# A change to a kernel

A Trainium2 kernel in Tile for eight cores. Each change is traced through the code before it is run; then its result is given, and at the end why.

## The inputs

From the reference program:

~~~python
kernel_name = 'mk_recurrent_d1_jaxref_r8_f07194'
_drawn_inputs = setup_float32
def setup_float32(seed: int=0):
    np.random.seed(seed)
    _w = jnp.asarray
    def _L0_attn_setup():
        import jax, jax.numpy as jnp
        import numpy as np
        key = jax.random.key(0)
        ks = jax.random.split(key, 5)
        B, S, D = (1, 512, 256)
        H, Dh = (16, 128)
        scale = 1.0 / np.sqrt(D).astype(np.float32)
        return {'x': jax.random.normal(ks[0], (B, S, D), dtype=jnp.float32), 'W_K': jax.random.normal(ks[1], (H, Dh, D), dtype=jnp.float32) * scale, 'W_Q': jax.random.normal(ks[2], (H, Dh, D), dtype=jnp.float32) * scale, 'W_V': jax.random.normal(ks[3], (H, Dh, D), dtype=jnp.float32) * scale, 'W_O': jax.random.normal(ks[4], (D, H * Dh), dtype=jnp.float32) * scale}
    _L0_attn_in = _L0_attn_setup()
    def _L0_ffn_setup():
        import jax, jax.numpy as jnp
        import numpy as np
        B_, S, D = (4, 512, 256)
        OUT = 256
        E, R = (8, 16)
        ALPHA = 32.0
        SCALING = ALPHA / R
        key = jax.random.key(0)
        ks = jax.random.split(key, 6)
        x = jax.random.normal(ks[0], (B_, S, D), dtype=jnp.float32)
        W_base = jax.random.normal(ks[1], (OUT, D), dtype=jnp.float32) * D ** (-0.5)
        b_base = jax.random.normal(ks[2], (OUT,), dtype=jnp.float32) * 0.01
        router_W = jax.random.normal(ks[3], (E, D), dtype=jnp.float32) * D ** (-0.5)
        A = jax.random.normal(ks[4], (E, R, D), dtype=jnp.float32) * D ** (-0.5)
        Bw = jax.random.normal(ks[5], (E, OUT, R), dtype=jnp.float32) * 0.02
        return {'x': x, 'W_base': W_base, 'b_base': b_base, 'router_W': router_W, 'A': A, 'Bw': Bw}
    _L0_ffn_in = _L0_ffn_setup()
    _d = {'L0_attn_x': _L0_attn_in['x'], 'L0_attn_W_K': _L0_attn_in['W_K'], 'L0_attn_W_Q': _L0_attn_in['W_Q'], 'L0_attn_W_V': _L0_attn_in['W_V'], 'L0_attn_W_O': _L0_attn_in['W_O'], 'L0_ffn_W_base': _L0_ffn_in['W_base'], 'L0_ffn_b_base': _L0_ffn_in['b_base'], 'L0_ffn_router_W': _L0_ffn_in['router_W'], 'L0_ffn_A': _L0_ffn_in['A'], 'L0_ffn_Bw': _L0_ffn_in['Bw']}
    _x0 = _d['L0_attn_x']
    _d['L0_attn_x'] = jax.random.normal(jax.random.fold_in(jax.random.key(0), 1), (1, 2048, 256), dtype=_x0.dtype)
    del _x0
    return _d
def setup_float32(seed=0):
    import zlib
    import numpy as np
    out = dict(_drawn_inputs(seed))
    spreads = {}
    factors = {'L0_ffn_b_base': 25.325}
    for name, (base, spread) in spreads.items():
        noise = np.random.default_rng([zlib.crc32(name.encode()), seed]).standard_normal(out[name].shape)
        drawn = base * np.exp(spread * noise) if base else spread * noise
        out[name] = jnp.asarray(drawn.astype(out[name].dtype))
    for name, factor in factors.items():
        out[name] = (out[name] * factor).astype(out[name].dtype)
    return out
def setup_inputs():
    return {k: jnp.asarray(v).astype(jnp.bfloat16) for k, v in setup_float32(0).items()}
~~~

## The kernel

This version passes the check below.

~~~python
from collections import deque
from concourse import mybir
import concourse.bass as bass
BF = mybir.dt.bfloat16
F32 = mybir.dt.float32
U32 = mybir.dt.uint32
AF = mybir.ActivationFunctionType
ALU = mybir.AluOpType
ET = mybir.EngineType
GROUPS = [list(range(8))]
EPS = 1e-5
SCALE = 1.0 / float(128.0 ** 0.5)
def input_shard_spec():
    return {}
def kernel(tc, ins, outs):
    nc = tc.nc
    x = ins["L0_attn_x"]
    wq_d, wk_d, wv_d, wo_d = (ins["L0_attn_W_" + n] for n in "QKVO")
    wb_d, bb_d = ins["L0_ffn_W_base"], ins["L0_ffn_b_base"]
    rw_d, a_d, bw_d = ins["L0_ffn_router_W"], ins["L0_ffn_A"], ins["L0_ffn_Bw"]
    out = outs[0]
    pid = nc.sync.partition_id()
    pair = pid // 2
    half = pid % 2
    quad = pid // 4
    quarter = pid % 4
    with (
        tc.sbuf_pool(name="const", bufs=1) as cp,
        tc.sbuf_pool(name="work", bufs=2) as wp,
        tc.sbuf_pool(name="xnp", bufs=4) as xnp,
        tc.sbuf_pool(name="pexp", bufs=8) as pxp,
        tc.psum_pool(name="ps_s", bufs=4) as ps_s,
        tc.psum_pool(name="ps_z", bufs=4) as ps_z,
        tc.manual_schedule(engines={ET.PE, ET.Activation, ET.DVE, ET.Pool, ET.SP}),
    ):
        def S(shape, dt):
            return ps_s.tile(shape, dt, name="s")
        def Z(shape, dt):
            return ps_z.tile(shape, dt, name="z")
        M = S
        xu = []
        for u in range(8):
            t = cp.tile([128, 2, 256], BF, name=f"xu{u}")
            xu.append(t)
        def load_x(eng, u):
            eng.dma_start(out=xu[u][:], in_=x[0, u * 256:(u + 1) * 256, :].rearrange("(t p) d -> p t d", p=128))
        for u in range(4):
            load_x(nc.scalar, u)
        w_sb = {}
        for n, d in (("k", wk_d), ("q", wq_d), ("v", wv_d)):
            t = cp.tile([128, 2, 256], BF, name="w" + n)
            nc.sync.dma_start(out=t[:], in_=d[bass.ds(pid * 2, 2), :, :].rearrange("h p d -> p h d"))
            w_sb[n] = t
        for u in range(4, 8):
            load_x(nc.sync, u)
        xo = cp.tile([128, 4, 256], BF, name="xo")
        nc.sync.dma_start(out=xo[:, 0, :], in_=x[0, bass.ds(pid * 128, 128), :])
        nc.sync.dma_start(out=xo[:, 1, :], in_=x[0, bass.ds(pair * 128 + 1024, 128), :])
        nc.sync.dma_start(out=xo[:, 2, :], in_=x[0, bass.ds(quad * 128 + 1536, 128), :])
        nc.sync.dma_start(out=xo[:, 3, :], in_=x[0, bass.ds(quad * 128 + 1792, 128), :])
        wo_sb = cp.tile([128, 2, 256], BF, name="wo")
        nc.sync.dma_start(out=wo_sb[:], in_=wo_d[:, bass.ds(pid * 256, 256)].rearrange("(b p) f -> p b f", p=128))
        a_sb = cp.tile([128, 256], BF, name="a_sb")
        nc.sync.dma_start(out=a_sb[:], in_=a_d[:, :, :].rearrange("e r d -> (e r) d"))
        rw_sb = cp.tile([8, 256], BF, name="rw_sb")
        nc.sync.dma_start(out=rw_sb[:], in_=rw_d[:, :])
        wb_sb = cp.tile([128, 4, 256], BF, name="wb")
        nc.sync.dma_start(out=wb_sb[:, 0:2, :], in_=wb_d[:, :].rearrange("(b p) d -> p b d", p=128))
        nc.sync.dma_start(out=wb_sb[:, 2, :], in_=wb_d[bass.ds(half * 128, 128), :])
        nc.sync.dma_start(out=wb_sb[0:64, 3, :], in_=wb_d[bass.ds(quarter * 64, 64), :])
        bw_sb = cp.tile([128, 4, 8, 16], BF, name="bw_sb")
        for b in range(2):
            nc.sync.dma_start(out=bw_sb[:, b, :, :], in_=bw_d[:, b * 128:(b + 1) * 128, :].rearrange("e p r -> p e r"))
        nc.sync.dma_start(out=bw_sb[:, 2, :, :], in_=bw_d[:, bass.ds(half * 128, 128), :].rearrange("e p r -> p e r"))
        nc.sync.dma_start(out=bw_sb[0:64, 3, :, :], in_=bw_d[:, bass.ds(quarter * 64, 64), :].rearrange("e p r -> p e r"))
        bb_sb = cp.tile([1, 448], BF, name="bb_sb")
        nc.sync.dma_start(out=bb_sb[:, 0:256], in_=bb_d[:].unsqueeze(0))
        nc.sync.dma_start(out=bb_sb[:, 256:384], in_=bb_d[bass.ds(half * 128, 128)].unsqueeze(0))
        nc.sync.dma_start(out=bb_sb[:, 384:448], in_=bb_d[bass.ds(quarter * 64, 64)].unsqueeze(0))
        xr = cp.tile([128, 256], BF, name="xr")
        nc.sync.dma_start(out=xr[:, 0:128], in_=x[0, bass.ds(pair * 128 + 1024, 128), bass.ds(half * 128, 128)])
        nc.sync.dma_start(out=xr[:, 128:192], in_=x[0, bass.ds(quad * 128 + 1536, 128), bass.ds(quarter * 64, 64)])
        nc.sync.dma_start(out=xr[:, 192:256], in_=x[0, bass.ds(quad * 128 + 1792, 128), bass.ds(quarter * 64, 64)])
        ones_f = cp.tile([128, 512], BF, name="ones_f")
        nc.vector.memset(ones_f[:], 1.0)
        ident = cp.tile([128, 128], BF, name="ident")
        nc.gpsimd.affine_select(out=ident[:], in_=ones_f[:, 0:128], pattern=[[-1, 128]], compare_op=ALU.is_equal, fill=0.0,
                                base=0, channel_multiplier=1)
        mask2 = cp.tile([128, 2, 128], BF, name="mask2")
        for i in range(2):
            nc.gpsimd.affine_select(out=mask2[:, i, :], in_=ones_f[:, 0:128], pattern=[[1, 128]], compare_op=ALU.is_ge,
                                    fill=0.0, base=0, channel_multiplier=-1)
        eps_t = cp.tile([128, 1], F32, name="eps_t")
        nc.vector.memset(eps_t[:], EPS)
        iota8 = cp.tile([128, 8], F32, name="iota8")
        nc.gpsimd.iota(iota8[:], pattern=[[1, 8]], base=0, channel_multiplier=0, allow_small_or_imprecise_dtypes=True)
        warm = Z([128, 512], F32)
        for i in range(8):
            nc.tensor.matmul(warm[:], ones_f[:, 0:128], ones_f[:], start=True, stop=True)
        V = cp.tile([128, 16, 2, 129], BF, name="V")
        nc.vector.memset(V[:, :, :, 128:129], 1.0)
        xnT = cp.tile([128, 2, 2048], BF, name="xnT")
        kT = cp.tile([128, 2, 2048], BF, name="kT")
        qT = cp.tile([128, 2, 2048], BF, name="qT")
        rz_all = cp.tile([128, 32], F32, name="rz_all")
        def acopy(o, i):
            nc.scalar.activation(o, i, AF.Copy)
        def vcopy(o, i):
            nc.vector.tensor_copy(o, i)
        ln = {}
        def ln_alloc(key, n):
            st = wp.tile([128, n, 6], F32, name=f"st{n}")
            mv = cp.tile([128, n, 2], F32, name=f"mv{key}")
            sd = cp.tile([128, n], F32, name=f"sd{key}")
            r = cp.tile([128, n], F32, name=f"rstd{key}")
            ln[key] = (mv, sd, r, st)
        def ln_bn(key, xt, t):
            nc.vector.bn_stats(ln[key][3][:, t, :], xt[:, t, :])
        def ln_aggr(key, n):
            mv, sd, r, st = ln[key]
            for t in range(n):
                nc.vector.bn_aggr(mv[:, t, :], st[:, t, :])
        def ln_sd(key):
            mv, sd, r, st = ln[key]
            nc.scalar.activation(sd[:], mv[:, :, 1], AF.Sqrt, bias=eps_t[:, 0:1])
        def ln_stats(key, xt, n):
            ln_alloc(key, n)
            for t in range(n):
                ln_bn(key, xt, t)
            ln_aggr(key, n)
        def ln_rstd(key):
            nc.vector.reciprocal(ln[key][2][:], ln[key][1][:])
        xns = {}
        def ln_apply(u, engs):
            mv, _, r, _ = ln[u]
            xns[u] = xnp.tile([128, 2, 256], BF, name="xn")
            for t in range(2):
                e = nc.vector if engs[t] == "v" else nc.gpsimd
                e.tensor_scalar(out=xns[u][:, t, :], in0=xu[u][:, t, :], scalar1=mv[:, t, 0:1], scalar2=r[:, t:t + 1],
                                op0=ALU.subtract, op1=ALU.mult)
        def xpose(u):
            pt = S([128, 2, 256], BF)
            for t in range(2):
                for kb in range(2):
                    nc.tensor.transpose(pt[:, kb, t * 128:(t + 1) * 128], xns[u][:, t, kb * 128:(kb + 1) * 128], ident[:])
            acopy(xnT[:, :, u * 256:(u + 1) * 256], pt[:])
        wT = {}
        def wxpose(n, ev):
            pt = Z([128, 2, 2, 128], BF)
            for kb in range(2):
                for h in range(2):
                    nc.tensor.transpose(pt[:, kb, h, :], w_sb[n][:, h, kb * 128:(kb + 1) * 128], ident[:])
            t = cp.tile([128, 2, 2, 128], BF, name="wT" + n)
            ev(t[:], pt[:])
            wT[n] = t
        def proj_kq(u, n):
            us = slice(u * 256, (u + 1) * 256)
            pp = Z([128, 2, 256], F32)
            for h in range(2):
                for kb in range(2):
                    nc.tensor.matmul(pp[:, h, :], wT[n][:, kb, h, :], xnT[:, kb, us], start=(h == 0 and kb == 0),
                                     stop=(h == 1 and kb == 1), skip_group_check=True)
            acopy((kT if n == "k" else qT)[:, :, us], pp[:])
        def proj_v(u):
            pp = S([128, 2, 2, 128], F32)
            for t in range(2):
                tt = u * 2 + t
                for kb in range(2):
                    nc.tensor.matmul(pp[:, t, :, :], xnT[:, kb, tt * 128:(tt + 1) * 128], wT["v"][:, kb, :, :],
                                     start=(kb == 0 and t == 0), stop=(kb == 1 and t == 1), skip_group_check=True)
            vcopy(V[:, u * 2:u * 2 + 2, :, 0:128], pp[:])
        ln_stats(0, xu[0], 2)
        ln_sd(0)
        ln_alloc(1, 2)
        ln_bn(1, xu[1], 0)
        ln_rstd(0)
        ln_apply(0, "vv")
        ln_bn(1, xu[1], 1)
        ln_aggr(1, 2)
        wxpose("k", acopy)
        xpose(0)
        ln_sd(1)
        wxpose("q", acopy)
        wxpose("v", vcopy)
        ln_alloc(2, 2)
        ln_bn(2, xu[2], 0)
        ln_rstd(1)
        ln_apply(1, "vp")
        ln_bn(2, xu[2], 1)
        ln_aggr(2, 2)
        for u in range(8):
            if u + 1 < 8:
                xpose(u + 1)
            if u + 3 < 8:
                ln_stats(u + 3, xu[u + 3], 2)
            elif u == 5:
                ln_stats("o", xo, 4)
            if u == 0:
                ln_sd(2)
            if u + 2 < 8:
                ln_rstd(u + 2)
                ln_apply(u + 2, "vp")
            elif u == 6:
                ln_rstd("o")
            proj_kq(u, "k")
            if u + 3 < 8:
                ln_sd(u + 3)
            elif u == 5:
                ln_sd("o")
            proj_kq(u, "q")
            if u < 7:
                proj_v(u)
        wts = {}
        def t_wo():
            pt = M([128, 2, 256], BF)
            for h in range(2):
                for b in range(2):
                    nc.tensor.transpose(pt[:, h, b * 128:(b + 1) * 128], wo_sb[:, b, h * 128:(h + 1) * 128], ident[:])
            wts["wo"] = cp.tile([128, 2, 256], BF, name="woT")
            vcopy(wts["wo"][:], pt[:])
        def t_wb():
            pt = M([128, 2, 448], BF)
            for kb in range(2):
                for b in range(3):
                    nc.tensor.transpose(pt[:, kb, b * 128:(b + 1) * 128], wb_sb[:, b, kb * 128:(kb + 1) * 128], ident[:])
                nc.tensor.transpose(pt[:, kb, 384:448], wb_sb[0:64, 3, kb * 128:(kb + 1) * 128], ident[0:64, 0:64])
            wts["wb"] = cp.tile([128, 2, 448], BF, name="wbT")
            vcopy(wts["wb"][:], pt[:])
        def t_ar():
            pt = M([128, 2, 136], BF)
            for kb in range(2):
                nc.tensor.transpose(pt[:, kb, 0:128], a_sb[:, kb * 128:(kb + 1) * 128], ident[:])
                nc.tensor.transpose(pt[:, kb, 128:136], rw_sb[:, kb * 128:(kb + 1) * 128], ident[0:8, 0:8])
            wts["ar"] = cp.tile([128, 2, 136], BF, name="arT")
            vcopy(wts["ar"][:], pt[:])
        def t_bw():
            pt = M([128, 448], BF)
            nc.tensor.transpose(pt[:, 384:448], bw_sb[0:64, 3, :, :].rearrange("p e r -> p (e r)"), ident[0:64, 0:64])
            for b in range(3):
                nc.tensor.transpose(pt[:, b * 128:(b + 1) * 128], bw_sb[:, b, :, :].rearrange("p e r -> p (e r)"), ident[:])
            wts["bw"] = cp.tile([128, 448], BF, name="bwT")
            nc.vector.tensor_scalar(out=wts["bw"][:], in0=pt[:], scalar1=2.0, scalar2=None, op0=ALU.mult)
        gates = {}
        xhl = [cp.tile([128, 2, 256], BF, name=f"xhl{i}") for i in range(4)]
        def ffn_x(i):
            mvo, _, ro, _ = ln["o"]
            xf = wp.tile([128, 256], F32, name="xf")
            nc.gpsimd.tensor_scalar(out=xf[:], in0=xo[:, i, :], scalar1=mvo[:, i, 0:1], scalar2=ro[:, i:i + 1],
                                    op0=ALU.subtract, op1=ALU.mult)
            nc.gpsimd.tensor_copy(xhl[i][:, 0, :], xf[:])
            nc.gpsimd.tensor_tensor(out=xhl[i][:, 1, :], in0=xf[:], in1=xhl[i][:, 0, :], op=ALU.subtract)
        COLS = [(0, 256), (256, 128), (384, 64), (384, 64)]
        def ffn_tasks(i):
            st = {"x": xhl[i]}
            c0, n = COLS[i]
            def f1():
                pt = M([128, 2, 2, 128], BF)
                for l in range(2):
                    for kb in range(2):
                        nc.tensor.transpose(pt[:, l, kb, :], st["x"][:, l, kb * 128:(kb + 1) * 128], ident[:])
                st["xT"] = wp.tile([128, 2, 2, 128], BF, name="xoT")
                vcopy(st["xT"][:], pt[:])
            def f2():
                ph = M([128, 136], F32)
                arT, xT = wts["ar"], st["xT"]
                for kb in range(2):
                    nc.tensor.matmul(ph[:], xT[:, 0, kb, :], arT[:, kb, :], start=(kb == 0), stop=False, skip_group_check=True)
                for kb in range(2):
                    nc.tensor.matmul(ph[:, 128:136], xT[:, 1, kb, :], arT[:, kb, 128:136], start=False, stop=(kb == 1),
                                     skip_group_check=True)
                lg = wp.tile([128, 8], F32, name="lg")
                vcopy(lg[:], ph[:, 128:136])
                mx = wp.tile([128, 8], F32, name="mx")
                mi = wp.tile([128, 8], U32, name="mi")
                nc.vector.max_with_indices(mx[:], mi[:], lg[:])
                mif = wp.tile([128, 1], F32, name="mif")
                vcopy(mif[:], mi[:, 0:1])
                oh = wp.tile([128, 8], F32, name="oh")
                nc.vector.tensor_scalar(out=oh[:], in0=iota8[:], scalar1=mif[:, 0:1], scalar2=None, op0=ALU.is_equal)
                st["hm"] = wp.tile([128, 8, 16], BF, name="hm")
                nc.vector.tensor_tensor(out=st["hm"][:], in0=ph[:, 0:128].rearrange("p (e r) -> p e r", r=16),
                                        in1=oh[:].unsqueeze(2).to_broadcast([128, 8, 16]), op=ALU.mult)
            def f3():
                pt = M([128, 128], BF)
                nc.tensor.transpose(pt[:], st["hm"][:].rearrange("p e r -> p (e r)"), ident[:])
                st["hmT"] = wp.tile([128, 128], BF, name="hmT")
                vcopy(st["hmT"][:], pt[:])
            def f4():
                pb = M([128, n], F32)
                for kb in range(2):
                    nc.tensor.matmul(pb[:], st["xT"][:, 0, kb, :], wts["wb"][:, kb, c0:c0 + n], start=(kb == 0), stop=False)
                nc.tensor.matmul(pb[:], ones_f[0:1, 0:128], bb_sb[:, c0:c0 + n], start=False, stop=False)
                nc.tensor.matmul(pb[:], st["hmT"][:], wts["bw"][:, c0:c0 + n], start=False, stop=True)
                th = wp.tile([128, n], F32, name=f"th{n}")
                nc.scalar.activation(th[:], pb[:], AF.Tanh, scale=0.5)
                gates[i] = cp.tile([128, n], F32, name=f"gate{i}")
                nc.vector.scalar_tensor_tensor(out=gates[i][:], in0=th[:], scalar=1.0, in1=pb[:], op0=ALU.add, op1=ALU.mult)
            return [f1, f2, f3, f4]
        PT = [(0, 8), (8, 4), (12, 2), (14, 2)]
        part = [cp.tile([128, n, 256], BF, name=f"part{i}") for i, (_, n) in enumerate(PT)]
        bg = deque()
        cur = [0]
        def later(d, *fns, gap=2):
            base = cur[0] + d
            for i, f in enumerate(fns):
                bg.append((base + i * gap, f))
        def run_bg(limit=1):
            ready = [e for e in bg if e[0] <= cur[0]]
            for e in ready[:limit]:
                bg.remove(e)
                e[1]()
        def scores(s):
            qs, nq, h = s["qs"], s["nq"], s["h"]
            ps = S([128, 512], F32)
            p = pxp.tile([128, 512], BF, name="p")
            tot = 0
            for kt, off, q0 in s["tiles"]:
                n = nq - q0
                tot += n
                nc.tensor.matmul(ps[:, off:off + n], kT[:, h, kt * 128:(kt + 1) * 128], qT[:, h, qs + q0:qs + nq],
                                 start=(off == 0), stop=True, skip_group_check=True)
            nc.scalar.activation(p[:, 0:tot], ps[:, 0:tot], AF.Exp, scale=SCALE)
            s["p"] = p
        def mask(s):
            p = s["p"]
            if s["diag"]:
                w = 128 * len(s["tiles"])
                nc.vector.tensor_tensor(out=p[:, 0:w], in0=p[:, 0:w], in1=mask2[:].rearrange("p a b -> p (a b)")[:, 0:w],
                                        op=ALU.mult)
        zt = {}
        started = set()
        def av(s):
            qs, nq, h, p = s["qs"], s["nq"], s["h"], s["p"]
            for zi in range(nq // 256):
                key = (qs, h, zi)
                if s["first"]:
                    zt[key] = Z([128, 2, 129], F32)
                z = zt[key]
                todo = [(kt, off, q0, j) for kt, off, q0 in s["tiles"] for j in (2 * zi, 2 * zi + 1) if j * 128 >= q0]
                for i, (kt, off, q0, j) in enumerate(todo):
                    st = key not in started
                    started.add(key)
                    o = off + j * 128 - q0
                    nc.tensor.matmul(z[:, j % 2, :], p[:, o:o + 128], V[:, kt, h, :], start=st,
                                     stop=(s["last"] and i == len(todo) - 1), skip_group_check=True)
                if s["last"]:
                    norm(qs, h, zi)
            if s["last"]:
                d = [(lambda: zxpose(qs, nq, h))]
                if h == 1:
                    d += [(lambda zi=zi: oproj(qs, zi)) for zi in range(nq // 256)]
                if s["final"]:
                    for f in d:
                        f()
                else:
                    later(3, *d)
                if h == 1:
                    i = {512: 0, 1024: 1, 1536: 2}.get(qs)
                    if i is not None:
                        later(8, lambda: reduce_scatter(i))
                        later((24, 20, 14)[i], lambda: gate_out(i))
        zns, zTs = {}, {}
        def norm(qs, h, zi):
            z = zt[(qs, h, zi)]
            col = h * 16 + qs // 128 + 2 * zi
            if zi == 0:
                zns[(qs, h)] = wp.tile([128, 4, 128], BF, name="zn")
            rz = rz_all[:, col:col + 2]
            nc.vector.reciprocal(rz, z[:, :, 128])
            nc.vector.tensor_tensor(out=zns[(qs, h)][:, 2 * zi:2 * zi + 2, :], in0=z[:, :, 0:128],
                                    in1=rz.unsqueeze(2).to_broadcast([128, 2, 128]), op=ALU.mult)
        def zxpose(qs, nq, h):
            pt = M([128, 4, 128], BF)
            for j in range(nq // 128):
                nc.tensor.transpose(pt[:, j, :], zns[(qs, h)][:, j, :], ident[:])
            if h == 0:
                zTs[qs] = wp.tile([128, 2, 512], BF, name="zT")
            if qs == 1792 and h == 1:
                vcopy(zTs[qs][:, h, 0:128], pt[:, 0, :])
                acopy(zTs[qs][:, h, 128:256], pt[:, 1, :])
            else:
                vcopy(zTs[qs][:, h, 0:nq], pt[:].rearrange("p a b -> p (a b)")[:, 0:nq])
        def oproj(qs, zi):
            po = M([128, 2, 256], F32)
            for j2 in range(2):
                j = zi * 2 + j2
                for hh in range(2):
                    nc.tensor.matmul(po[:, j2, :], zTs[qs][:, hh, j * 128:(j + 1) * 128], wts["wo"][:, hh, :],
                                     start=(j2 == 0 and hh == 0), stop=(j2 == 1 and hh == 1), skip_group_check=True)
            t = qs // 128 + 2 * zi
            i = sum(t >= t0 for t0, _ in PT) - 1
            dst = part[i][:, t - PT[i][0]:t - PT[i][0] + 2, :]
            if qs == 1792:
                vcopy(dst[:, 0, :], po[:, 0, :])
                acopy(dst[:, 1, :], po[:, 1, :])
            else:
                vcopy(dst, po[:])
        srs = {}
        def by_rank(i):
            n = COLS[i][1]
            return part[i][:] if i == 0 else part[i][:].rearrange("p t (f d) -> p (t f) d", d=n)
        def reduce_scatter(i):
            sr = cp.tile([128, COLS[i][1]], BF, name=f"sr{i}")
            with tc.collective(replica_groups=GROUPS, shared_outs=[sr[:]], shared_ins=[part[i][:]], sems=1) as cc:
                (recv,) = cc.sems
                inc = cc.remote_dma_broadcast_einops(sr[:], by_rank(i), remote_sem=recv, reduce="R p S q -> S p q", op=ALU.add)
                cc.wait_inc(recv, inc, acquire=[sr[:]], acquire_for_writing=[part[i][:]])
            srs[i] = sr
        def alltoall(i):
            n = COLS[i][1]
            al = cp.tile([128, 8, n], BF, name="al")
            with tc.collective(replica_groups=GROUPS, shared_outs=[al[:]], sems=1) as cc:
                (recv,) = cc.sems
                inc = cc.remote_dma_broadcast_einops(al[:], by_rank(i), remote_sem=recv, rearrange="R p S q -> S p R q")
                cc.wait_inc(recv, inc, acquire=[al[:]])
            ps = M([128, n], F32)
            for r in range(8):
                nc.tensor.matmul(ps[:], ident[:], al[:, r, :], start=(r == 0), stop=(r == 7))
            srs[i] = ps
        def gate_out(i):
            n = COLS[i][1]
            sg = cp.tile([128, n], F32, name=f"sg{i}")
            nc.vector.scalar_tensor_tensor(out=sg[:], in0=srs[i][:], scalar=0.5, in1=gates[i][:], op0=ALU.mult, op1=ALU.mult)
            og = cp.tile([128, n], BF, name=f"og{i}")
            xres = (xo[:, 0, :], xr[:, 0:128], xr[:, 128:192], xr[:, 192:256])[i]
            nc.vector.tensor_tensor(out=og[:], in0=sg[:], in1=xres, op=ALU.add)
            ev = cp.tile([128, 8, n], BF, name=f"ev{i}")
            with tc.collective(replica_groups=GROUPS, shared_outs=[ev[:]], sems=1) as cc:
                (recv,) = cc.sems
                inc = cc.remote_dma_broadcast_einops(ev[:], og[:], remote_sem=recv, repeat="R p q -> S p R q")
                cc.wait_inc(recv, inc, acquire=[ev[:]])
            t0, nt = PT[i]
            nc.sync.dma_start(out=out[0, t0 * 128:(t0 + nt) * 128, :].rearrange("(t p) d -> p t d", p=128),
                              in_=ev[:].rearrange("p r q -> p (r q)").rearrange("p (t d) -> p t d", d=256))
        def block_steps(qs, nq):
            k0 = qs // 128
            if nq == 512:
                dg = [[(k0, 0, 0)], [(k0 + 3, 0, 384), (k0 + 1, 128, 128)], [(k0 + 2, 0, 256)]]
                full = [[(k, 0, 0)] for k in range(k0)]
            else:
                dg = [[(k0 + 1, 0, 128), (k0, 128, 0)]]
                full = [[(k, 0, 0), (k + 1, 256, 0)] for k in range(0, k0, 2)]
            lst = [(t, False) for t in full[:2]] + [(t, True) for t in dg] + [(t, False) for t in full[2:]]
            res = []
            for h in range(2):
                for i, (t, dd) in enumerate(lst):
                    last = i == len(lst) - 1
                    res.append(dict(qs=qs, nq=nq, h=h, tiles=t, diag=dd, first=(i == 0), last=last,
                                    final=(last and qs == 1792 and h == 1)))
            return res
        order = [s for qs, nq in ((0, 512), (512, 512), (1024, 512), (1536, 256), (1792, 256)) for s in block_steps(qs, nq)]
        emitted = [0, 0]
        def emit_scores(n):
            while emitted[0] < min(n, len(order)):
                scores(order[emitted[0]])
                emitted[0] += 1
        def emit_masks(n):
            while emitted[1] < min(n, len(order)):
                mask(order[emitted[1]])
                emitted[1] += 1
        emit_scores(2)
        proj_v(7)
        t_wo()
        for i in range(4):
            ffn_x(i)
        later(4, t_wb, t_ar, t_bw)
        for i, d in enumerate((20, 31, 43, 52)):
            later(d, *ffn_tasks(i), gap=3)
        for i, s in enumerate(order):
            cur[0] = i
            emit_scores(i + 4)
            emit_masks(i + 3)
            av(s)
            run_bg(1)
        while bg:
            cur[0] += 1
            run_bg(1)
        alltoall(3)
        gate_out(3)
~~~

## The check

Each version is built for the chip and then run in the instruction-level simulator with its race detector on. The run must end, and the outputs must be finite and agree with the reference within bounds. A version can fail by a data race, a semaphore race, a deadlock, NaN or inf, wrong values, a read of memory that it has not written, or a refusal by the build. The simulator fills memory that was never written with NaN and refuses most reads of bytes that still belong to an earlier tile. Tile gives a tile its slot at its first write; tiles of one tag take their slots in the order in which the code first writes them, while other ready work may be reordered; a deadlock over slots is found when the kernel is built.

## Change 1, to the kernel above

~~~diff
--- before.py
+++ after.py
@@ -29,15 +29,17 @@
         tc.sbuf_pool(name="work", bufs=2) as wp,
         tc.sbuf_pool(name="xnp", bufs=4) as xnp,
         tc.sbuf_pool(name="pexp", bufs=8) as pxp,
-        tc.psum_pool(name="ps_s", bufs=4) as ps_s,
-        tc.psum_pool(name="ps_z", bufs=4) as ps_z,
+        tc.psum_pool(name="ps_s", bufs=3) as ps_s,
+        tc.psum_pool(name="ps_z", bufs=3) as ps_z,
+        tc.psum_pool(name="ps_m", bufs=2) as ps_m,
         tc.manual_schedule(engines={ET.PE, ET.Activation, ET.DVE, ET.Pool, ET.SP}),
     ):
         def S(shape, dt):
             return ps_s.tile(shape, dt, name="s")
         def Z(shape, dt):
             return ps_z.tile(shape, dt, name="z")
-        M = S
+        def M(shape, dt):
+            return ps_m.tile(shape, dt, name="m")
         xu = []
         for u in range(8):
             t = cp.tile([128, 2, 256], BF, name=f"xu{u}")
@@ -92,6 +94,8 @@
                                     fill=0.0, base=0, channel_multiplier=-1)
         eps_t = cp.tile([128, 1], F32, name="eps_t")
         nc.vector.memset(eps_t[:], EPS)
+        mhalf = cp.tile([128, 8], F32, name="mhalf")
+        nc.gpsimd.memset(mhalf[:], -0.5)
         iota8 = cp.tile([128, 8], F32, name="iota8")
         nc.gpsimd.iota(iota8[:], pattern=[[1, 8]], base=0, channel_multiplier=0, allow_small_or_imprecise_dtypes=True)
         warm = Z([128, 512], F32)
@@ -128,6 +132,10 @@
             for t in range(n):
                 ln_bn(key, xt, t)
             ln_aggr(key, n)
+        def ln_pow(key, n):
+            mv, sd, r, st = ln[key]
+            nc.gpsimd.tensor_scalar(out=sd[:], in0=mv[:, :, 1], scalar1=EPS, scalar2=None, op0=ALU.add)
+            nc.gpsimd.tensor_tensor(out=r[:], in0=sd[:], in1=mhalf[:, 0:n], op=ALU.pow)
         def ln_rstd(key):
             nc.vector.reciprocal(ln[key][2][:], ln[key][1][:])
         xns = {}
@@ -139,30 +147,31 @@
                 e.tensor_scalar(out=xns[u][:, t, :], in0=xu[u][:, t, :], scalar1=mv[:, t, 0:1], scalar2=r[:, t:t + 1],
                                 op0=ALU.subtract, op1=ALU.mult)
         def xpose(u):
-            pt = S([128, 2, 256], BF)
+            pt = M([128, 2, 256], BF)
             for t in range(2):
                 for kb in range(2):
                     nc.tensor.transpose(pt[:, kb, t * 128:(t + 1) * 128], xns[u][:, t, kb * 128:(kb + 1) * 128], ident[:])
             acopy(xnT[:, :, u * 256:(u + 1) * 256], pt[:])
         wT = {}
         def wxpose(n, ev):
-            pt = Z([128, 2, 2, 128], BF)
+            pt = S([128, 2, 2, 128], BF)
             for kb in range(2):
                 for h in range(2):
                     nc.tensor.transpose(pt[:, kb, h, :], w_sb[n][:, h, kb * 128:(kb + 1) * 128], ident[:])
             t = cp.tile([128, 2, 2, 128], BF, name="wT" + n)
             ev(t[:], pt[:])
             wT[n] = t
-        def proj_kq(u, n):
+        def proj_kq(u, n, pool=None):
             us = slice(u * 256, (u + 1) * 256)
-            pp = Z([128, 2, 256], F32)
+            pp = (pool or M)([128, 2, 256], F32)
             for h in range(2):
                 for kb in range(2):
                     nc.tensor.matmul(pp[:, h, :], wT[n][:, kb, h, :], xnT[:, kb, us], start=(h == 0 and kb == 0),
                                      stop=(h == 1 and kb == 1), skip_group_check=True)
-            acopy((kT if n == "k" else qT)[:, :, us], pp[:])
-        def proj_v(u):
-            pp = S([128, 2, 2, 128], F32)
+            ev = vcopy if (n == "q" and u >= 1) else acopy
+            ev((kT if n == "k" else qT)[:, :, us], pp[:])
+        def proj_v(u, pool=None):
+            pp = (pool or M)([128, 2, 2, 128], F32)
             for t in range(2):
                 tt = u * 2 + t
                 for kb in range(2):
@@ -178,38 +187,30 @@
         ln_bn(1, xu[1], 1)
         ln_aggr(1, 2)
         wxpose("k", acopy)
+        ln_sd(1)
         xpose(0)
-        ln_sd(1)
         wxpose("q", acopy)
+        ln_rstd(1)
+        ln_apply(1, "vv")
         wxpose("v", vcopy)
-        ln_alloc(2, 2)
-        ln_bn(2, xu[2], 0)
-        ln_rstd(1)
-        ln_apply(1, "vp")
-        ln_bn(2, xu[2], 1)
-        ln_aggr(2, 2)
-        for u in range(8):
-            if u + 1 < 8:
-                xpose(u + 1)
-            if u + 3 < 8:
-                ln_stats(u + 3, xu[u + 3], 2)
-            elif u == 5:
-                ln_stats("o", xo, 4)
-            if u == 0:
-                ln_sd(2)
-            if u + 2 < 8:
-                ln_rstd(u + 2)
-                ln_apply(u + 2, "vp")
-            elif u == 6:
-                ln_rstd("o")
-            proj_kq(u, "k")
-            if u + 3 < 8:
-                ln_sd(u + 3)
-            elif u == 5:
-                ln_sd("o")
-            proj_kq(u, "q")
-            if u < 7:
-                proj_v(u)
+        ln_stats(2, xu[2], 2)
+        ln_pow(2, 2)
+        proj_kq(0, "k", Z)
+        xpose(1)
+        proj_kq(0, "q", S)
+        ln_stats(3, xu[3], 2)
+        ln_pow(3, 2)
+        proj_v(0, Z)
+        ln_apply(2, "vv")
+        proj_kq(1, "k", S)
+        proj_kq(1, "q", Z)
+        xpose(2)
+        proj_v(1, S)
+        ln_apply(3, "vp")
+        for u in (4, 5):
+            ln_stats(u, xu[u], 2)
+            ln_pow(u, 2)
+        ln_apply(4, "pp")
         wts = {}
         def t_wo():
             pt = M([128, 2, 256], BF)
@@ -458,19 +459,56 @@
             while emitted[1] < min(n, len(order)):
                 mask(order[emitted[1]])
                 emitted[1] += 1
-        emit_scores(2)
-        proj_v(7)
-        t_wo()
-        for i in range(4):
-            ffn_x(i)
-        later(4, t_wb, t_ar, t_bw)
-        for i, d in enumerate((20, 31, 43, 52)):
-            later(d, *ffn_tasks(i), gap=3)
+        def ln_late(u):
+            ln_stats(u, xu[u], 2)
+            ln_pow(u, 2)
+            ln_apply(u, "pp")
+        def ln_own():
+            ln_stats("o", xo, 4)
+            ln_pow("o", 4)
+            for i in range(4):
+                ffn_x(i)
+        pinned = {}
+        def pin(step, f, *args):
+            pinned.setdefault(step, []).append((f, args))
+        pin(0, proj_kq, 2, "k")
+        pin(1, xpose, 3)
+        pin(1, proj_kq, 2, "q")
+        pin(2, proj_v, 2)
+        pin(3, proj_kq, 3, "k")
+        pin(4, proj_kq, 3, "q")
+        pin(4, xpose, 4)
+        pin(5, proj_v, 3)
+        pin(5, ln_apply, 5, "pp")
+        pin(6, proj_kq, 4, "k")
+        pin(7, proj_kq, 4, "q")
+        pin(8, xpose, 5)
+        pin(8, ln_late, 6)
+        pin(9, proj_v, 4)
+        pin(10, proj_kq, 5, "k")
+        pin(11, proj_kq, 5, "q")
+        pin(12, ln_late, 7)
+        pin(13, proj_v, 5)
+        pin(15, ln_own)
+        pin(16, xpose, 6)
+        pin(21, proj_kq, 6, "k")
+        pin(22, proj_kq, 6, "q")
+        pin(24, xpose, 7)
+        pin(25, proj_v, 6)
+        pin(28, proj_kq, 7, "k")
+        pin(30, proj_kq, 7, "q")
+        pin(31, proj_v, 7)
+        later(7, t_wo)
+        later(20, t_wb, t_ar, t_bw)
+        for i, d in enumerate((27, 37, 47, 54)):
+            later(d, *ffn_tasks(i), gap=2)
         for i, s in enumerate(order):
             cur[0] = i
             emit_scores(i + 4)
             emit_masks(i + 3)
             av(s)
+            for f, args in pinned.get(i, ()):
+                f(*args)
             run_bg(1)
         while bg:
             cur[0] += 1
~~~

### Trace

1. Hunks in diff order.
 - Pools: `ps_s` 4→3, `ps_z` 4→3, new `ps_m` with 2 buffers; `M` gets its own tag `m`.
 - New constant `mhalf` [128,8] F32, written by Pool memset.
 - New `ln_pow`: Pool add and pow into `sd` and `r`.
 - `xpose` moves to `M` and `wxpose` to `S`. `proj_kq` and `proj_v` take a pool argument. The q copy moves to DVE for u >= 1.
 - The prologue loop over eight units is replaced by units 0 and 1, plus layer norms up to unit 5.
 - The main loop gets `ln_late`, `ln_own` and a `pinned` table that spreads the transposes and projections of units 2..7 over steps 0..31. `emit_scores(2)` is removed, and the `later` offsets change.

2. PSUM space. Each tile takes one bank: 3+3+2 = 8, the number of banks per partition. The largest `m` shapes are [128,2,256] F32 and [128,2,2,128] F32 = 2048 bytes each and [128,2,448] BF = 1792 bytes, so all fit one bank. `alltoall` holds [128,64] F32, which also fits. Closed by the count.

3. `ln_pow` operands. `mv[:, :, 1]`, `sd`, `r` and `mhalf[:, 0:n]` are all SBUF, so Pool may read them; the PSUM prohibition is not touched. `mhalf` has 8 columns and n is 2 or 4. Pool writes `mhalf` before any `ln_pow` reads it. Whether Pool hazards are waited on matters, because the Trainium skill says consecutive Pool instructions are no barrier between Q7 cores. Here the add and the pow work on the same partitions of the same core, so no other core's share is read. The value is (var+EPS)^-0.5, the same as the sqrt and reciprocal pair. The Trainium skill does not say whether pow is taken by Pool's tensor_tensor; nothing printed speaks against it.

4. Prologue, units 0 and 1. `ln_rstd(0)` and `ln_apply(0, "vv")` precede `xpose(0)`. `ln_sd(1)`, `ln_rstd(1)` and `ln_apply(1, "vv")` precede `xpose(1)`. `proj_kq(0, "k", Z)` follows `wxpose("k")` and `xpose(0)`. `proj_kq(1, …)` follows `xpose(1)`. After the prologue, kT, qT and V hold units 0 and 1, columns 0..511. `xpose(2)` has also run. `xnp` has four slots. The fifth `xn` (u=4) reuses unit 0's slot, whose reader `xpose(0)` came earlier in the code. The sixth (u=5, pin 5) reuses unit 1's. Units 6 (pin 8) and 7 (pin 12) reuse units 2 and 3, transposed in the prologue and at pin 1. No slot cycle appears there.

5. Step numbers of `order`. For (0,512), k0=0, so `full` is empty and `dg` has three entries; two heads give indices 0..5. For (512,512), k0=4, giving 3+4 = 7 per head: indices 6..19. For (1024,512), 3+8 = 11 per head: 20..41. For (1536,256), 1+6 = 7 per head: 42..55. For (1792,256), 1+7 = 8 per head: 56..71.

6. When are the scores emitted? The loop runs `emit_scores(i + 4)` first, then masks, `av(s)`, and only then `for f, args in pinned.get(i, ())`. Trip i=0 emits 0..3, i=1 emits 4, i=2 emits 5, and i=3 emits 6. So index n (n >= 4) is emitted on trip n-3, after the pins of trips up to n-4 only.

7. Index 6 is emitted at i=3. Its dict is qs=512, nq=512, h=0, and its tiles are `full[0]` = [(0, 0, 0)]. `scores` reads `qT[:, h, qs + q0:qs + nq]` = qT[:, 0, 512:1024], which is units 2 and 3. Who has written those columns? `pin(1, proj_kq, 2, "q")` wrote 512:768 on trip 1. The writer of 768:1024 is `pin(4, proj_kq, 3, "q")`, which runs at the end of trip 4. Has any other writer of `qT` run? The prologue calls `proj_kq` only for units 0 and 1, and the old loop that did all eight is removed. So the matmul of index 6 is traced before the only write of half its moving operand.

8. Could the scheduler repair this? Dependencies follow the traced order: with the read first, the later copy into 768:1024 is a write after a read, so it is held behind the matmul. `manual_schedule` names PE, ACT, DVE, Pool and SP, so PE keeps its order. The order is thus enforced, only the wrong way round; it is not a data race. Index 7, emitted at i=4 before that trip's pins, reads the same columns for kt=1, also unwritten.

9. What do those bytes hold? `qT` has its own tag in `cp` with one buffer, so no earlier tile sits there. They have never been written, and the simulator holds NaN in them. The NaN would pass to ps[:, 256:512], through exp into `p`, and at i=6 into z for j=2 and j=3. The read by the matmul comes before all of that.

10. The remaining pins. kT for unit 2 (pin 0) and unit 3 (pin 3) precede index 8, kt=4, emitted at i=5, and index 9, kt=7 and 5, at i=6. V for unit 3 (pin 5) precedes `av` of index 9 at i=9. Index 20 is emitted at i=17 and needs q of units 4 and 5, written at pins 7 and 11. Index 42 at i=39 needs q of unit 6 at pin 22; index 56 at i=53 needs q of unit 7 at pin 30. kT of unit 7 (pin 28) and V (pin 31) also come in time. Only block 512 is served late.

11. Background work. `t_wo` is due at 7. The first `oproj` for qs=0 comes from `later(3, …)` at step 5, so the zxpose is due at 8 and the oproj tasks at 10 and 12. `run_bg` takes the first ready entry of the queue, and `t_wo` is queued first, at 7. `ln_own` at 15 precedes `ffn_tasks(0)` at 27, and `xhl` is written by `ffn_x` inside it. `t_ar` is due at 22 and `t_bw` at 24, before their users. These close.

12. Weighing. The read of qT[:, 0, 768:1024] by index 6 happens on every schedule, since its write is traced one trip later. Support for pow on Pool is unconfirmed but not contradicted. The forecast is a read of never-written memory at the scores matmul of index 6; if that read is let through, it would show as NaN.

Verdict before the run: it reads memory that it has not written, or goes out of bounds (chance of passing: 4 in 100).

### Result

The version read memory that it had not written, or went out of bounds.

~~~text
concourse.bass_interp.WorkerFailure: Worker process crashed during simulation: 1 (exit code 1), 2 (exit code 1), 3 (exit code 1), 4 (exit code 1), 5 (exit code 1), 6 (exit code 1), 7 (exit code 1), 8 (exit code 1)
Worker 1 raised RuntimeError: Attempt to read data for sbuf tensor qT_195 (id: 34) accessed memory that's partially uninitialized
(The other workers' errors are in this exception's `raised`, and on stderr.)
~~~

## Trying a fix

Step 7 found it: `qT_195`, "partially uninitialized" in worker 1's message, is the half-written `qT[:, 0, 512:1024]` of index 6. `pin(4, proj_kq, 3, "q")` sets it off. That write must be traced by trip 2, after trip 1's `xpose(3)`; moving it keeps the lookahead.

~~~diff
--- before.py
+++ after.py
@@ -475,7 +475,7 @@
         pin(1, xpose, 3)
         pin(1, proj_kq, 2, "q")
+        pin(2, proj_kq, 3, "q")
         pin(2, proj_v, 2)
         pin(3, proj_kq, 3, "k")
-        pin(4, proj_kq, 3, "q")
         pin(4, xpose, 4)
         pin(5, proj_v, 3)
~~~

Unit 3's q columns are now written on trip 2, before `scores` of index 6 on trip 3. Later blocks already have their q, k and V in time. The move adds no tile; the two `m` slots are freed by copies that come earlier in code order, so no cycle arises. The remaining risk is a fault that the crash hid, such as the values of `ALU.pow` on Pool or the late collectives. Passing is likely. Chance of passing: 90 in 100.

The patched version passed the check.

The pass confirms the cause and shows that neither `ALU.pow` on Pool nor the late collectives hid a second fault that the check catches; the patched version was not run on a chip. The patch cures the fault by moving one write ahead of its first reader. It gives up a little of the spread: trip 2 now carries two projections, and trip 4 only `xpose(4)`.

## Why change 1 failed

A tile's write must be traced before its read, since the dependency follows the traced order; the code and the message bear this out. In the kernel before the change, a loop over all eight units ran both `proj_kq` calls before `emit_scores(2)`, so no score preceded its q. A chip would be harmed: the matmul would multiply whatever bytes lay there (not run).

The trace in hindsight. Steps 6 and 7 decided it, and steps 8 and 9 explain why nothing repairs it. Step 1 is false in "the transposes and projections of units 2..7 over steps 0..31": the transpose of unit 2, `xpose(2)`, stands in the prologue, as step 4 itself says, and the pinned transposes are those of units 3..7. Step 3's doubt about `pow` on Pool is settled for build and simulator: the patched version keeps `ln_pow` and passed. Step 3's view of the Pool cores was not tested on a chip (not run).

To carry over. When a projection loop is broken up and pinned into a loop that emits scores several steps ahead, compare each pin with the trip on which its first reader is traced, which for `scores` is the trip on which the lookahead emits it and for `av` its own trip, and check every unit the reader's slice spans.
